# A change to a kernel

A Trainium2 kernel in raw Bass for eight cores. Each change is traced through the code before it is run; then its result is given, and at the end why.

## The inputs

From the reference program:

~~~python
kernel_name = 'mk_adaln_d1_jaxref_r8_c58ec4'
~~~

The reference program's inputs, by name, type and shape, before any split over the cores:

~~~text
L0_attn_x: float32 [8, 512, 128]
L0_attn_wq: float32 [1024, 128]
L0_attn_wk: float32 [1024, 128]
L0_attn_wv: float32 [1024, 128]
L0_attn_wo: float32 [128, 1024]
L0_ffn_g_shared: float32 [128]
L0_ffn_W1_s: float32 [2, 128, 512]
L0_ffn_b1_s: float32 [2, 512]
L0_ffn_W2_s: float32 [2, 512, 128]
L0_ffn_b2_s: float32 [2, 128]
L0_ffn_g_routed: float32 [128]
L0_ffn_W1_r: float32 [8, 128, 512]
L0_ffn_b1_r: float32 [8, 512]
L0_ffn_W2_r: float32 [8, 512, 128]
L0_ffn_b2_r: float32 [8, 128]
L0_ffn_centroids: float32 [128, 8]
L0_c: float32 [8, 128]
L0_wmod: float32 [128, 768]
~~~

## The kernel

This version passes the check below. Parts that the changes do not touch are left out, as marked.

~~~python
from contextlib import ExitStack
import concourse.bass as bass
from concourse import mybir
F32 = mybir.dt.float32
F32R = mybir.dt.float32r
ACT = mybir.ActivationFunctionType
ALU = mybir.AluOpType
AX = mybir.AxisListType
CORES = 8
P = 128
SEQ, C = 512, 128
CHUNKS, DH = 16, 64
PAIRS = CHUNKS // 2
GT = SEQ // CHUNKS
NPOS = GT * CHUNKS
GROUPS = SEQ // GT
QUADS, GQ = SEQ // P, P // GT
IT = NPOS // P
KQ = GQ * IT
TILES = QUADS * KQ
E_S, E_R, HID = 2, 8, 512
E = E_S + E_R
HT = HID // P
TOPK = 2
EPS_LN = 1e-5
EPS_RMS = float(2.0 ** -23)
EULER = 2.718281828459045
RING_S, RING_T, RING_P = 3, 2, 6
RING_H, RING_G, RING_Y, RING_W = 2, 4, 5, 2
EARLY = 7
T_LAG = 5
QK_AT, V_AT, Y_AT = ((1, 3, 8, 11), (0, 3, 8, 11), (0, 3, 8, 11)), ((6, 14), (6, 14), (6, 14)), (12, 14, 15, 15)
QK_OUT, QK_LO, V_OUT = 0, 1, 0
PV_AT = (13, 13, 13, 13, 17, 17, 17, 17)
O_AT = 18
TAIL, LAST_TAIL = 32, 77
LAST_PV, LAST_O, LAST_Y = (69, 73), 74, 77
LAST = 97
HALF_SEQ = SEQ // 2
E_HALVED = 6
HALF_TWO = (0, HALF_SEQ)
UNITS = ([(e, h, t, HALF_SEQ) for t in HALF_TWO for e in range(E_HALVED) for h in range(HT)]
         + [(e, h, 0, SEQ) for e in range(E_HALVED, E - 1) for h in range(HT)]
         + [(E - 1, h, t, HALF_SEQ) for t in HALF_TWO for h in range(HT)])
NU, NA = len(UNITS), E_HALVED * HT
MOD_AT, MOD_STEP, WARM, KEEP_WARM = 2, 2, 6, 1
SPLIT_PLAN = ((9, 33), (34, 38), (39, 43), (44, 45), (46, 48), (49, 51), (52, 53), (54, 56), (68, 73), (82, 83), (84, 88))
SPLIT_SLOTS = [k for first, last in SPLIT_PLAN for k in range(first, last)]
COPY_BEHIND = (1, 2, 5)
FIRST_V_AT, X_AT, Z_AT = (2, 5), 2, 10
GAINS_AT, CENT_AT = (9, 11, 13, 15, 18, 20, 23, 25), 17
A_AT = (66, 67, 69, 72, 74, 76, 76, 77, 77, 77, 78, 78, 78, 79, 79, 79, 82, 82, 82, 82, 85, 85, 87, 88, 89, 90, 91,
        91, 94, 94, 94, 95, 96)
ROUTE_STEP = 13
W2_LAG, END = 4, 9
GATES_AT = 31
SUMS = 1 + E_R
SUM_AT = (34, 48, 51, 52, 53, 56, 63, 64, 69, 71)
FRONT_AT, BACK_AT = (68, 69), 72
ACC_AT = (51, 53, 56, 58, 59)
def end_of(n):
    e = min(n + 1, E - 1)
    return max(u for u in range(NU) if UNITS[u][0] == e and (n != SUMS - 1 or UNITS[u][2] == 0))
def sum_of(e):
    return max(0, e - E_S + 1)
def chain(eng, sem):
    seen = [0]
    def link(ins):
        seen[0] += 1
        ins.then_inc(sem, 1)
        eng.wait_ge(sem, seen[0])
    return link
def program(nc, dram):
    with ExitStack() as ctx:
        sem = lambda name: ctx.enter_context(nc.semaphore(name))
        sb = lambda name, shape, dt=F32: ctx.enter_context(nc.sbuf_tensor("t_" + name, shape, dt))
        psum = lambda name: ctx.enter_context(nc.psum_tensor(name, [P, 512], F32))
# ... lines 78 to 81 left out
        unH, unL = sb("unH", [P, SEQ], F32R), sb("unL", [P, SEQ], F32R)
        wq, wk, wv, wo = (sb(name, [P, CHUNKS * DH]) for name in ("wq", "wk", "wv", "wo"))
        raw = sb("raw", [P, RING_W, 2, HID])
        b1, b2T, cent, g2 = sb("b1", [P, E * HT]), sb("b2T", [P, E]), sb("cent", [P, E_R]), sb("g2", [P, 2])
# ... lines 86 to 92 left out
        Q, KH, KL = (sb(name, [P, 2, GQ, NPOS], F32R) for name in ("Q", "KH", "KL"))
        V = sb("V", [P, 2, GQ, IT, DH])
        prob = sb("prob", [P, RING_P, NPOS])
        PT = sb("PT", [P, GQ, IT, NPOS])
        O = sb("O", [P, PAIRS, P])
# ... lines 98 to 106 left out
        gates = nc.dram_tensor("gates", (E_R, SEQ), F32, kind="Internal").ap()
        GH, GL = KH[:, 1], KL[:, 1]
        acc = PT[:, 3, 3, :]
        def part(n):
            return PT[:, n // IT, n % IT, :]
        w_late = (Q[:, 0], KH[:, 0], KL[:, 0])
        W_PARTS = ("w1H", "w1L", "w2H", "w2L")
        def weights(name, e):
            return w_early[name][:, e, :] if e < EARLY else w_late[e - EARLY][:, W_PARTS.index(name), :]
        bank_s = [psum("bank_s%d" % i) for i in range(RING_S)]
        bank_t = [psum("bank_t%d" % i) for i in range(RING_T)]
        bank_o, bank_qkv, bank_yu = psum("bank_o"), psum("bank_qkv"), psum("bank_yu")
        VW = IT * DH
        ps_y, ps_u = bank_yu[:, 0:C], bank_yu[:, C:2 * C]
        first_k, first_q = (bank_s[0], bank_s[1], bank_s[2], bank_qkv), (bank_yu, bank_o)
        first_v = (bank_t[1][:, 0:VW], bank_t[1][:, VW:2 * VW], bank_o[:, 0:VW], bank_o[:, VW:2 * VW])
        ps_mod, ps_modT, ps_z = bank_yu, bank_t[1][:, 0:2 * P], (bank_t[0], bank_t[0], bank_o, bank_o)
        bank_h, bank_y = (bank_s[0], bank_s[1]), (bank_t[0], bank_t[1], bank_o, bank_s[2], bank_qkv)
        bank_x, bank_back = bank_yu, (bank_yu, bank_t[0])
        c_loaded, small_loaded = sem("c_loaded"), sem("small_loaded")
        wmod_loaded = [sem("wmod_loaded%d" % i) for i in range(2)]
        x_loaded = [sem("x_loaded%d" % q) for q in range(QUADS)]
        wk_loaded = [sem("wk_loaded%d" % i) for i in range(2)]
        wq_loaded, hq_ready, wv_loaded, wo_loaded = sem("wq_loaded"), sem("hq_ready"), sem("wv_loaded"), sem("wo_loaded")
        expert_loaded = [sem("expert_loaded%d" % i) for i in range(RING_W)]
        const_ready, zero_ready, exp_c, silu_ready, modT_done, modT_ready, mod_done, mod_out, wo_ready = map(sem, (
            "const_ready", "zero_ready", "exp_c", "silu_ready", "modT_done", "modT_ready", "mod_done", "mod_out", "wo_ready"))
        mv_ready, rstd_ready, z_ready, zT_done, h_ready = map(sem, (
            "mv_ready", "rstd_ready", "z_ready", "zT_done", "h_ready"))
        first_k_done, qk_done, part_hi, part_lo, k_copied, v_done, first_v_ready, v_ready = map(sem, (
            "first_k_done", "qk_done", "part_hi", "part_lo", "k_copied", "v_done", "first_v_ready", "v_ready"))
        s_done, max_done, exp_done, rden_done, p_scaled, t_done, t_out, pv_done, o_dve, o_act, y_done = map(sem, (
            "s_done", "max_done", "exp_done", "rden_done", "p_scaled", "t_done", "t_out", "pv_done", "o_dve", "o_act",
            "y_done"))
        x_new, mv2_ready, rstd2_ready, u_ready, ms_ready, rr_ready, un_ready, x_out = map(sem, (
            "x_new", "mv2_ready", "rstd2_ready", "u_ready", "ms_ready", "rr_ready", "un_ready", "x_out"))
        unT_done, un_hi, un_lo, logit_done, logit_out, score_exp, cent_ready = map(sem, (
            "unT_done", "un_hi", "un_lo", "logit_done", "logit_out", "score_exp", "cent_ready"))
        w_split, h_done, g_ready, g_hi, g_lo, w2_done, y_gated, acc_done = map(sem, (
            "w_split", "h_done", "g_ready", "g_hi", "g_lo", "w2_done", "y_gated", "acc_done"))
        gate_ready, gT_done, gT_out, gate_out, back_done, res_ready, stored = map(sem, (
            "gate_ready", "gT_done", "gT_out", "gate_out", "back_done", "res_ready", "stored"))
        gates_stored, gate_loaded = sem("gates_stored"), [sem("gate_loaded%d" % i) for i in range(2)]
        dve_chain, pool_chain = sem("dve_chain"), sem("pool_chain")
        HALF = (slice(0, DH), slice(DH, P))
        def wait(eng, s, count):
            if count > 0:
                eng.wait_ge(s, count)
        def by_group(rows, bank):
            return bank[rows, :].rearrange("p (c g t) -> p c g t", c=4, g=GQ)
        def into_groups(buf, rows, par, half, odd):
            v = buf[rows, par, :, :].rearrange("p g (c o t) -> p o c g t", o=2, t=GT)
            return v[:, odd, 4 * half:4 * half + 4]
        def o_half(m, p, odd):
            slot = (2 * p + m) % GQ
            return (O[HALF[odd], :, slot * GT:(slot + 1) * GT],
                    bank_o[HALF[m], :].rearrange("p (c o t) -> p o c t", o=2, t=GT)[:, odd])
        def qk_bank(quad, f):
            return first_q[f - 2] if quad == 0 else bank_qkv
        def v_bank(quad, slot):
            return first_v[slot] if quad == 0 else bank_qkv[:, slot % 2 * VW:(slot % 2 + 1) * VW]
        def tail_quad(k, offset):
            if k == LAST_TAIL + offset:
                return QUADS - 1
            q, r = divmod(k - TAIL - offset, KQ)
            return q if r == 0 and 0 <= q < QUADS - 1 else None
        def out_pair(k):
            if k == LAST_O:
                return GROUPS // 2 - 1
            p, r = divmod(k - O_AT, 8)
            return p if r == 0 and 0 <= p < GROUPS // 2 - 1 else None
        def units_at(k):
            return [u for u, at in enumerate(A_AT) if at == k]
        def y_bank(s, t0):
            return bank_y[(s + (s == SUMS - 1 and t0 > 0)) % RING_Y]
        def g_buffer(u):
            return prob[:, (TILES + u % RING_G) % RING_P, 0:UNITS[u][3]]
        LATE_UNITS = range(len(A_AT), NU + END)
        def pe_qk(pe, quad, f):
            w, half = (wk, wq)[f // 2], f % 2
            if quad == 0:
                pe.wait_ge(wq_loaded, 16)
            else:
                if quad > 1 or f > 1:
                    pe.wait_ge(v_ready, GQ * (quad - 1) + f - f % 2)
                if f % 2:
                    pe.wait_ge(part_lo, 2 * (4 * quad + f))
            pe.wait_ge(*((h_ready, quad + 1) if f < 2 else (hq_ready, quad + 1)))
            for c in range(4):
                pair = 4 * half + c
                mm = pe.matmul(qk_bank(quad, f)[:, c * P:(c + 1) * P], w[:, pair * P:(pair + 1) * P], (hT, hTq)[f // 2][:, quad, :],
                               start=True, stop=True)
            mm.then_inc(qk_done, 1)
        def pe_first_k(pe, n):
            half, odd = divmod(n, 2)
            if odd == 0:
                pe.wait_ge(wk_loaded[half], 16)
            pe.wait_ge(h_ready, 1)
            for c in range(4):
                chunk = 2 * (4 * half + c) + odd
                for m in range(2):
                    mm = pe.matmul(first_k[n][HALF[m], c * P:(c + 1) * P], wk[:, chunk * DH:(chunk + 1) * DH],
                                   hT[:, 0, :], start=True, stop=True, tile_position=(0, m * DH))
            mm.then_inc(first_k_done, 1)
        def pe_v(pe, quad, slot):
            if quad == 0 and slot == 0:
                pe.wait_ge(wv_loaded, 16)
            if quad == 0 and slot == 2:
                pe.wait_ge(part_lo, 8)
            if quad and slot % 2 == 0:
                pe.wait_ge(part_lo, 2 * (4 * quad + slot) + 4)
            rows = wv[:].rearrange("p (a c d) -> p c a d", c=4, d=DH)
            for c in range(4):
                mm = pe.matmul(v_bank(quad, slot)[c * GT:(c + 1) * GT, :], hT[:, quad, slot * GT:(slot + 1) * GT],
                               rows[:, c], start=True, stop=True, tile_position=(0, c * GT))
            mm.then_inc(v_done, 1)
        def pe_score(pe, k):
            if k < TILES:
                quad, kq = divmod(k, KQ)
                par, slot, i = quad % 2, kq // IT, k % IT
                if k == 0:
                    pe.wait_ge(part_lo, 6)
                if k == 2:
                    pe.wait_ge(part_lo, 8)
                if quad and kq == 0:
                    pe.wait_ge(part_lo, 8 * (quad + 1))
                    pe.wait_ge(k_copied, 64 * quad)
                wait(pe, exp_done, k - RING_S + 1)
                for part in (KH, KL):
                    mm = pe.matmul(bank_s[k % RING_S][:], Q[:, par, slot, i * P:(i + 1) * P], part[:, par, slot, :],
                                   start=(part is KH), stop=(part is KL))
                mm.then_inc(s_done, 1)
        def pe_turn(pe, k):
            kt = k - T_LAG
            if 0 <= kt < TILES:
                if kt == 0:
                    pe.wait_ge(h_ready, 2)
                if kt == 1:
                    pe.wait_ge(first_v_ready, 2)
                pe.wait_ge(p_scaled, kt + 1)
                wait(pe, t_out, kt - RING_T + 1)
                for a in range(IT):
# ... lines 249 to 251 left out
        def pe_values(pe, k):
            quad, kq = divmod(k, KQ)
            if quad + 1 < QUADS and kq in V_AT[quad]:
                for slot in range(2):
                    pe_v(pe, quad + 1, 2 * V_AT[quad].index(kq) + slot)
        def pe_products(pe, k):
            for j, at in enumerate(PV_AT):
                p, r = divmod(k - at, 8)
                if r == 0 and 0 <= p < GROUPS // 2 - 1:
                    pe_pv(pe, p, j)
                if k == LAST_PV[j // IT]:
                    pe_pv(pe, GROUPS // 2 - 1, j)
        def pe_project(pe, k):
            quad, kq = divmod(k, KQ)
            if quad + 1 < QUADS and kq in QK_AT[quad]:
                pe_qk(pe, quad + 1, QK_AT[quad].index(kq))
        def pe_out(pe, k):
            quad, kq = k // KQ - 1, k % KQ
            last = k == LAST_Y
            if last:
                quad = QUADS - 1
            elif not (kq in Y_AT and 0 <= quad < QUADS - 1):
                return
            if last or kq == Y_AT[0]:
                pe.wait_ge(o_dve, 4 * (quad + 1))
                pe.wait_ge(o_act, 4 * (quad + 1))
                wait(pe, logit_out, quad)
                pe.wait_ge(wo_ready, 2)
            for c in range(PAIRS):
                if last or kq == Y_AT[c // 2]:
                    mm = pe.matmul(ps_y, O[:, c, :], wo[:, c * C:(c + 1) * C], start=(c == 0), stop=(c == PAIRS - 1),
                                   skip_group_check=True)
            if last or kq == Y_AT[-1]:
                mm.then_inc(y_done, 1)
        def pe_tail(pe, k):
# ... lines 287 to 292 left out
            if quad is not None:
                if quad == 0:
                    pe.wait_ge(cent_ready, 1)
                pe.wait_ge(un_lo, quad + 1)
                cols = slice(quad * P, (quad + 1) * P)
                for n, (un, ce) in enumerate(((unH, centH), (unL, centH), (unH, centL))):
                    mm = pe.matmul(ps_u[:, 0:E_R], un[:, cols], ce[:], start=(n == 0), stop=(n == 2),
                                   skip_group_check=True)
                mm.then_inc(logit_done, 1)
        def pe_slot(pe, k):
            pe_values(pe, k)
            pe_score(pe, k)
            pe_turn(pe, k)
            pe_out(pe, k)
            pe_project(pe, k)
            pe_products(pe, k)
            pe_tail(pe, k)
            for u in units_at(k):
                pe_unit(pe, u)
        def pe_pv(pe, p, j):
            half, a = divmod(j, IT)
            cols = slice(half * NPOS // 2, (half + 1) * NPOS // 2)
            if a == 0:
                pe.wait_ge(t_out, 8 * p + IT + 2 * (half + 1))
            if j == 0:
                pe.wait_ge(*((v_ready, 2 * p + 2 - GQ) if p > 1 else (first_v_ready, GQ)))
                pe.wait_ge(h_ready, QUADS)
                wait(pe, o_dve, 2 * p)
                wait(pe, o_act, 2 * p)
            for m in range(2):
                g = 2 * p + m
                mm = pe.matmul(bank_o[HALF[m], cols], V[:, (g // GQ) % 2, g % GQ, a, :], PT[:, g % GQ, a, cols],
                               start=(a == 0), stop=(a == IT - 1), tile_position=(0, m * DH), skip_group_check=True)
            if j == 7:
                mm.then_inc(pv_done, 1)
        def pe_unit(pe, u):
# ... lines 329 to 348 left out
            if 0 <= v < NU:
# ... lines 350 to 358 left out
                if first and t0 == 0:
                    wait(pe, y_gated, s - RING_Y + 1)
                elif first and s == SUMS - 1:
                    wait(pe, y_gated, s - RING_Y + 2)
                if h == 0:
# ... lines 364 to 370 left out
        BACK_ROWS = (acc, part(SUMS - 3), part(SUMS - 2), part(SUMS - 1))
        def back_at(q):
            return bank_back[q // 2][:, q % 2 * P:(q % 2 + 1) * P]
        def pe_back(pe, half, rows):
            for n in rows:
                if n == 0:
                    pe.wait_ge(acc_done, SUMS - 4)
                    pe.wait_ge(y_gated, SUMS - 3)
                if n == 1:
                    pe.wait_ge(y_gated, SUMS - 2)
                if n == 2:
                    pe.wait_ge(y_gated, SUMS - 1)
                if n == 3:
                    pe.wait_ge(y_gated, SUMS + half)
                for q in range(2 * half, 2 * half + 2):
                    mm = pe.matmul(back_at(q), BACK_ROWS[n][:, q * P:(q + 1) * P], ident[:],
                                   start=(n == 0 and q % 2 == 0), stop=(n == 3), is_transpose=True, skip_group_check=True)
                if n == 3:
                    mm.then_inc(back_done, 1)
        def act_qk(act, quad, f):
            for odd in range(2):
                act.wait_ge(qk_done, 4 * quad + f - 1)
                act.activation(into_groups((KH, Q)[f // 2], HALF[0], quad % 2, f % 2, odd),
                               by_group(HALF[odd], qk_bank(quad, f)), ACT.Copy).then_inc(part_hi, 1)
        def act_score(act, k):
            if k < TILES:
                act.wait_ge(max_done, k + 1)
                wait(act, t_done, k - RING_P + 1)
                r = k % RING_P
                act.activation(prob[:, r, :], bank_s[k % RING_S][:], ACT.Exp, bias=nmax[:, r:r + 1],
                               accum_out=den[:, r:r + 1]).then_inc(exp_done, 1)
        def act_project(act, k):
            quad, kq = divmod(k - QK_OUT, KQ)
            if 0 <= quad and quad + 1 < QUADS and kq in QK_AT[quad]:
                act_qk(act, quad + 1, QK_AT[quad].index(kq))
        def act_turn(act, k):
            kt = k - T_LAG
            if 0 <= kt < TILES:
                g, i = divmod(kt, IT)
                act.wait_ge(t_done, kt + 1)
                if i == 0:
                    wait(act, pv_done, g // 2 - 1)
                act.activation(PT[:, g % GQ, :, i * P:(i + 1) * P],
                               bank_t[kt % RING_T][:].rearrange("p (a q) -> p a q", a=IT), ACT.Copy).then_inc(t_out, 1)
        def act_out(act, k):
            p = out_pair(k)
            if p is not None:
                act.wait_ge(pv_done, p + 1)
                wait(act, y_done, p // 2)
                for odd in range(2):
                    o, sums = o_half(1, p, odd)
                    act.activation(o, sums, ACT.Copy).then_inc(o_act, 1)
        def act_first_k(act, n):
            act.wait_ge(first_k_done, n + 1)
            act.activation(into_groups(KH, slice(0, P), 0, *divmod(n, 2)), by_group(slice(0, P), first_k[n]), ACT.Copy
                           ).then_inc(part_hi, 1)
        def act_first_v(act, slot):
            act.wait_ge(v_done, slot - slot % 2 + 2)
            act.activation(V[:, 0, slot, :, :], v_bank(0, slot).rearrange("p (a d) -> p a d", d=DH), ACT.Copy
                           ).then_inc(first_v_ready, 1)
        def act_slot(act, k):
# ... lines 432 to 440 left out
            if quad is not None:
                act.wait_ge(unT_done, quad + 1)
                act.activation(unH[:, quad * P:(quad + 1) * P], ps_u, ACT.Copy).then_inc(un_hi, 1)
            if k == TILES + 1:
                act.preload_act_table_set("gelu_and_others")
            for u in units_at(k):
                act_unit(act, u)
        def act_unit(act, u):
# ... lines 449 to 453 left out
                wait(act, g_lo, u - RING_G + 1)
                b = e * HT + h
                act.activation(g_buffer(u), bank_h[u % RING_H][:, 0:n], ACT.Gelu, bias=b1[:, b:b + 1]
                               ).then_inc(g_ready, 1)
            v = u - 1
            if 0 <= v < NU:
                n = UNITS[v][3]
                if v == 0:
                    act.wait_ge(s_done, TILES)
                wait(act, w2_done, v - RING_G + 1)
                act.wait_ge(g_ready, v + 1)
                act.activation(GH[:, v % RING_G, 0:n], g_buffer(v), ACT.Copy).then_inc(g_hi, 1)
            if u == GATES_AT + 1:
                act.wait_ge(gT_done, 1)
                act.activation(gT[0:E_R, :], bank_x[0:E_R, :], ACT.Copy).then_inc(gT_out, 1)
        def dve_qk(dve, quad, f, odd):
            dve.wait_ge(part_hi, 2 * (4 * quad + f) + odd + 1)
            hi, lo = ((KH, KL), (Q, Q))[f // 2]
            dve.tensor_tensor(into_groups(lo, HALF[f // 2], quad % 2, f % 2, odd), by_group(HALF[odd], qk_bank(quad, f)),
                              into_groups(hi, HALF[0], quad % 2, f % 2, odd), ALU.subtract).then_inc(part_lo, 1)
        def dve_first_k(dve, n):
            dve.wait_ge(part_hi, n + 1)
            dve.tensor_tensor(into_groups(KL, slice(0, P), 0, *divmod(n, 2)), by_group(slice(0, P), first_k[n]),
                              into_groups(KH, slice(0, P), 0, *divmod(n, 2)), ALU.subtract).then_inc(part_lo, 1)
        def dve_v(dve, quad, slot):
            dve.wait_ge(v_done, GQ * quad + slot - slot % 2 + 2)
            wait(dve, pv_done, 2 * (quad - 2) + slot // 2 + 1)
            dve.tensor_copy(V[:, quad % 2, slot, :, :], v_bank(quad, slot).rearrange("p (a d) -> p a d", d=DH)
                            ).then_inc(v_ready, 1)
        def dve_slot(dve, link, k):
            p = out_pair(k)
            if p is not None:
                dve.wait_ge(pv_done, p + 1)
                wait(dve, y_done, p // 2)
                for odd in range(2):
                    o, sums = o_half(0, p, odd)
                    dve.tensor_copy(o, sums).then_inc(o_dve, 1)
            if k < TILES:
                r = k % RING_P
                dve.wait_ge(s_done, k + 1)
                dve.tensor_reduce(nmax[:, r:r + 1], bank_s[k % RING_S][:], AX.X, ALU.max, negate=True
                                  ).then_inc(max_done, 1)
            quad, kq = divmod(k - V_OUT, KQ)
            if 0 <= quad and quad + 1 < QUADS and kq in V_AT[quad]:
                for slot in range(2):
                    dve_v(dve, quad + 1, 2 * V_AT[quad].index(kq) + slot)
            quad, kq = divmod(k - QK_LO, KQ)
            if 0 <= quad and quad + 1 < QUADS and kq in QK_AT[quad]:
                for odd in range(2):
                    dve_qk(dve, quad + 1, QK_AT[quad].index(kq), odd)
            if 1 <= k <= TILES:
                r = (k - 1) % RING_P
                dve.wait_ge(exp_done, k)
                dve.reciprocal(rden[:, r:r + 1], den[:, r:r + 1]).then_inc(rden_done, 1)
            dve_tail(dve, link, k)
            for u in units_at(k):
                dve_unit(dve, u)
        def dve_mod(dve, link, step):
            g, gc = mod[:, 0:4:3, :], modT[:, 2:3]
            if step == 0:
                dve.wait_ge(mod_out, 2)
                dve.tensor_scalar(sign[:], g, 0.0, 2.0, ALU.is_ge, ALU.mult)
                link(dve.tensor_scalar(signT[:], gc, 0.0, 2.0, ALU.is_ge, ALU.mult))
            if step == 1:
                dve.tensor_scalar(sign[:], sign[:], -1.0, None, ALU.add)
# ... lines 519 to 527 left out
            if step in (6, 7):
                if step == 6:
                    dve.wait_ge(wo_loaded, 16)
                w = wo[:].rearrange("p (a c) -> p a c", c=C)[:, (step - 6) * PAIRS // 2:(step - 5) * PAIRS // 2]
                dve.tensor_tensor(w, w, mod[:, 0, :].unsqueeze(1).to_broadcast([P, PAIRS // 2, C]), ALU.mult
                                  ).then_inc(wo_ready, 1)
        def dve_tail(dve, link, k):
# ... lines 535 to 543 left out
            if quad is not None:
                dve.wait_ge(rstd2_ready, quad + 1)
                link(dve.tensor_scalar(uq[:], xq[:], mv2[:, 0:1], rstd2[:], ALU.subtract, ALU.mult))
                link(dve.tensor_tensor(uq[:], uq[:], mod[:, 2, :], ALU.mult))
                dve.tensor_tensor(uq[:], uq[:], mod[:, 1, :], ALU.add).then_inc(u_ready, 1)
# ... lines 549 to 554 left out
            if quad is not None:
                cols = slice(quad * P, (quad + 1) * P)
                dve.wait_ge(un_hi, quad + 1)
                dve.tensor_tensor(unL[:, cols], ps_u, unH[:, cols], ALU.subtract).then_inc(un_lo, 1)
            quad = tail_quad(k, 10)
            if quad is not None:
# ... lines 561 to 588 left out
        def dve_unit(dve, u):
# ... lines 590 to 595 left out
            if u in ACC_AT:
                s = ACC_AT.index(u) + 1
                dve.wait_ge(y_gated, s + 1)
                wait(dve, acc_done, s - 1)
                dve.tensor_tensor(acc, part(0) if s == 1 else acc, part(s), ALU.add).then_inc(acc_done, 1)
            if u in SUM_AT:
                n = SUM_AT.index(u)
# ... lines 603 to 605 left out
                dve.wait_ge(w2_done, end_of(n) + 1)
                out, y = part(s)[:, cols], y_bank(s, cols.start)[:, cols]
                if s == 0:
                    ins = dve.tensor_scalar(out, y, b2s[:], modT[:, 2:3], ALU.add, ALU.mult)
                else:
                    dve.wait_ge(gate_out, s)
                    ins = dve.scalar_tensor_tensor(out=out, in0=y, scalar=b2T[:, E_S + s - 1:E_S + s], in1=out,
                                                   op0=ALU.add, op1=ALU.mult)
                ins.then_inc(y_gated, 1)
        def dve_back(dve, half):
            quads = slice(2 * half, 2 * half + 2)
            dve.wait_ge(back_done, half + 1)
            dve.tensor_tensor(x[:, quads, :], bank_back[half][:, 0:HALF_SEQ].rearrange("p (q c) -> p q c", c=C),
                              x[:, quads, :], ALU.add).then_inc(res_ready, 1)
        def split_step(pool, i):
# ... lines 621 to 624 left out
            if step == 0:
                pool.wait_ge(expert_loaded[e % RING_W], 32 * (e // RING_W + 1))
                k = 0 if e < E_S else 1
                split_link(pool.tensor_scalar(w1, w1, g2[:, k:k + 1], 1.0, ALU.mult, ALU.mult))
            if step == 1:
                split_link(pool.tensor_scalar(weights("w1H", e), w1, 1.0, 0.0, ALU.mult, ALU.add))
            if step == 2:
                pool.tensor_tensor(weights("w1L", e), w1, weights("w1H", e), ALU.subtract).then_inc(w_split, 1)
            if step == 3:
                split_link(pool.tensor_scalar(weights("w2H", e), w2, 1.0, 0.0, ALU.mult, ALU.add))
            if step == 4:
                pool.tensor_tensor(weights("w2L", e), w2, weights("w2H", e), ALU.subtract).then_inc(w_split, 1)
        pool_links = []
        def split_link(ins):
            pool_links[0](ins)
        def pool_slot(pool, k):
# ... lines 641 to 655 left out
                pool.tensor_tensor(rr[:], rr[:], minus_half[:], ALU.pow).then_inc(rr_ready, 1)
                pool_links[0](pool.tensor_tensor(gu[:], uq[:], mod[:, 3, :], ALU.mult))
                pool.tensor_tensor(x[:, quad, :], xq[:], gu[:], ALU.add).then_inc(x_out, 1)
            quad = tail_quad(k, 11)
            if quad is not None:
                pool.wait_ge(logit_out, quad + 1)
                pool.tensor_tensor(score[:, quad, :], euler[:], neg_logit[:, quad, :], ALU.pow).then_inc(score_exp, 1)
            if k in SPLIT_SLOTS:
                split_step(pool, SPLIT_SLOTS.index(k))
        def load_expert(eng, e):
            w1, w2, i = ("w1s", "w2s", e) if e < E_S else ("w1r", "w2r", e - E_S)
            done = expert_loaded[e % RING_W]
            eng.dma_start(raw[:, e % RING_W, 0, :], dram[w1][i]).then_inc(done, 16)
            eng.dma_start(raw[:, e % RING_W, 1, :].rearrange("p (h c) -> p h c", h=HT),
                          dram[w2][i].rearrange("(h p) c -> p h c", p=P)).then_inc(done, 16)
        def copy_keys(sp, quad):
            for half in range(2):
                for buf, ready in ((KH, part_hi), (KL, part_lo)):
                    sp.wait_ge(ready, 2 * (4 * quad + half) + 2)
                    cols = slice(8 * half * GT, 8 * (half + 1) * GT)
                    sp.dma_start(buf[HALF[1], quad % 2, :, cols].bitcast(F32),
                                 buf[HALF[0], quad % 2, :, cols].bitcast(F32)).then_inc(k_copied, 16)
        block = ctx.enter_context(nc.Block())
        @block.sync
        def _(sp):
            xr = dram["x"].rearrange("(q p) c -> p q c", p=P)
            sp.dma_start(x[:, 0, :], xr[:, 0, :]).then_inc(x_loaded[0], 16)
            sp.dma_start(wmod[:, 0:2 * C], dram["wmod"][:, 0:2 * C]).then_inc(wmod_loaded[0], 16)
            for i in range(2):
                cols = slice(i * 4 * P, (i + 1) * 4 * P)
                sp.dma_start(wk[:, cols], dram["wkT"][:, cols]).then_inc(wk_loaded[i], 16)
            sp.dma_start(wq[:], dram["wqT"]).then_inc(wq_loaded, 16)
            for q in range(1, QUADS):
                sp.dma_start(x[:, q, :], xr[:, q, :]).then_inc(x_loaded[q], 16)
            sp.dma_start(wv[:], dram["wvT"]).then_inc(wv_loaded, 16)
            sp.dma_start(wmod[:, 2 * C:], dram["wmod"][:, 2 * C:]).then_inc(wmod_loaded[1], 16)
            for name, t in (("cent", cent), ("g2", g2), ("b1", b1), ("b2T", b2T)):
                sp.dma_start(t[:], dram[name]).then_inc(small_loaded, 16)
            sp.dma_start(wo[:], dram["woT"]).then_inc(wo_loaded, 16)
            sp.wait_ge(mod_done, 2)
            for e in range(E):
                if e >= RING_W:
                    sp.wait_ge(w_split, 2 * (e - RING_W + 1))
                load_expert(sp, e)
                if e in COPY_BEHIND:
                    copy_keys(sp, COPY_BEHIND.index(e) + 1)
            sp.wait_ge(gT_out, 1)
            sp.dma_start(gates, gT[0:E_R, :]).then_inc(gates_stored, 16)
            sp.wait_ge(gates_stored, 16)
            for s in range(1, SUMS):
                sp.dma_start(part(s), gates[s - 1, :].partition_broadcast(P)).then_inc(gate_loaded[(s - 1) // 4], 16)
            out = dram["out"].rearrange("(q p) c -> p q c", p=P)
            for i in range(2):
                half = slice(i * QUADS // 2, (i + 1) * QUADS // 2)
                sp.wait_ge(res_ready, i + 1)
                sp.dma_start(out[:, half, :], x[:, half, :]).then_inc(stored, 16)
            sp.wait_ge(stored, 32)
        @block.tensor
        def _(pe):
            pe.wait_ge(zero_ready, 1)
            for i in range(WARM):
                pe.matmul(bank_s[0][:, 0:P], uq[:], uq[:], start=True, stop=True)
            pe.wait_ge(silu_ready, 1)
            pe.wait_ge(wmod_loaded[0], 16)
            for k in range(2):
                mm = pe.matmul(ps_modT[:, k * P:(k + 1) * P], wmod[:, k * C:(k + 1) * C], scB[:], start=True, stop=True)
            mm.then_inc(modT_done, 1)
            pe.wait_ge(const_ready, 1)
            pe.wait_ge(z_ready, 1)
            pe.transpose(ps_z[0][:, 0:P], hT[:, 0, :], ident[:]).then_inc(zT_done, 1)
            for i in range(KEEP_WARM):
                pe.matmul(bank_s[0][:, 0:P], uq[:], uq[:], start=True, stop=True)
            for n in range(4):
                pe_first_k(pe, n)
            for f in range(2, 4):
                pe_qk(pe, 0, f)
            pe.wait_ge(z_ready, 2)
            pe.transpose(ps_z[1][:, P:2 * P], hT[:, 1, :], ident[:]).then_inc(zT_done, 1)
            for k in range(LAST):
                pe_slot(pe, k)
                if k == Z_AT:
                    pe.wait_ge(z_ready, QUADS)
                    pe.wait_ge(first_v_ready, GQ)
                    for q in range(2, QUADS):
                        mm = pe.transpose(ps_z[q][:, q * P:(q + 1) * P], hT[:, q, :], ident[:])
                    mm.then_inc(zT_done, 1)
                if k in FIRST_V_AT:
                    for slot in range(2):
                        pe_v(pe, 0, 2 * FIRST_V_AT.index(k) + slot)
                if k == MOD_AT:
                    pe.wait_ge(wmod_loaded[1], 16)
                    pe.matmul(ps_mod[:], scB[:], wmod[:, 2 * C:6 * C], start=True, stop=True).then_inc(mod_done, 1)
                if k == MOD_AT + MOD_STEP:
                    pe.wait_ge(mod_out, 1)
                    pe.matmul(ps_mod[:, 0:1], wmod[:, 5 * C:6 * C], scB[:, 0:1], start=True, stop=True).then_inc(mod_done, 1)
            for u in LATE_UNITS:
                for half in range(2):
                    if u == FRONT_AT[half]:
                        pe.wait_ge(gT_out, 1)
                        pe_back(pe, half, (0, 1))
                if u == BACK_AT:
                    pe_back(pe, 0, (2, 3))
                pe_unit(pe, u)
            pe_back(pe, 1, (2, 3))
        @block.scalar
        def _(act):
            act.preload_act_table_set("exp_and_others")
            act.dma_start(cT[:], dram["cT"]).then_inc(c_loaded, 16)
            act.wait_ge(c_loaded, 16)
            act.activation(ec[:], cT[:], ACT.Exp, scale=-1.0).then_inc(exp_c, 1)
            act.wait_ge(modT_ready, 1)
            def modulated(q):
                act.wait_ge(zT_done, min(q, 2) + 1)
                act.activation(hT[:, q, :], ps_z[q][:, q * P:(q + 1) * P], ACT.Identity, scale=modT[:, 1:2],
                               bias=modT[:, 0:1]).then_inc(h_ready, 1)
            modulated(0)
            for n in range(4):
                act_first_k(act, n)
            for f in range(2, 4):
                act_qk(act, 0, f)
            modulated(1)
            for k in range(LAST):
                act_slot(act, k)
                if k in FIRST_V_AT:
                    for slot in range(2):
                        act_first_v(act, 2 * FIRST_V_AT.index(k) + slot)
                if k == Z_AT:
                    for q in range(2, QUADS):
                        modulated(q)
                if k == MOD_AT:
                    act.wait_ge(mod_done, 1)
                    act.activation(mod[:].rearrange("p k c -> p (k c)"), ps_mod[:], ACT.Copy).then_inc(mod_out, 1)
                if k == MOD_AT + MOD_STEP:
                    act.wait_ge(mod_done, 2)
                    act.activation(modT[:, 2:3], ps_mod[:, 0:1], ACT.Copy).then_inc(mod_out, 1)
            for u in LATE_UNITS:
                act_unit(act, u)
        @block.vector
        def _(dve):
            link = chain(dve, dve_chain)
            def statistics(q):
                dve.wait_ge(x_loaded[q], 16)
                wait(dve, mv_ready, q)
                link(dve.bn_stats(stats[:], x[:, q, :]))
                dve.bn_aggr(mv[:, q, :], stats[:]).then_inc(mv_ready, 1)
            dve.memset(uq[:], 0.0).then_inc(zero_ready, 1)
            statistics(0)
            dve.wait_ge(exp_c, 1)
            link(dve.tensor_scalar(ec[:], ec[:], 1.0, None, ALU.add))
            link(dve.reciprocal(ec[:], ec[:]))
            dve.tensor_tensor(scB[:], ec[:].to_broadcast([P, P]), cT[:].to_broadcast([P, P]), ALU.mult
                              ).then_inc(silu_ready, 1)
            dve.wait_ge(rstd_ready, 1)
            dve.tensor_scalar(hT[:, 0, :], x[:, 0, :], mv[:, 0, 0:1], rstd[:, 0:1], ALU.subtract, ALU.mult
                              ).then_inc(z_ready, 1)
            dve.wait_ge(modT_done, 1)
            dve.tensor_copy(modT[:, 0:1], ps_modT[:, 0:1])
            dve.tensor_scalar(modT[:, 1:2], ps_modT[:, P:P + 1], 1.0, None, ALU.add).then_inc(modT_ready, 1)
            dve_first_k(dve, 0)
            dve_first_k(dve, 1)
            statistics(1)
            dve_first_k(dve, 2)
            dve_first_k(dve, 3)
            for f in range(2, 4):
                for odd in range(2):
                    dve_qk(dve, 0, f, odd)
            for k in range(LAST):
                dve_slot(dve, link, k)
                if k == X_AT:
                    for q in range(2, QUADS):
                        statistics(q)
                if k in GAINS_AT:
                    dve_mod(dve, link, GAINS_AT.index(k))
                if k == CENT_AT:
                    dve.wait_ge(small_loaded, 64)
                    link(dve.tensor_copy(centH[:], cent[:]))
                    dve.tensor_tensor(centL[:], cent[:], centH[:], ALU.subtract).then_inc(cent_ready, 1)
                    dve.tensor_tensor(b2s[:], b2T[:, 0:1], b2T[:, 1:2], ALU.add)
            for u in LATE_UNITS:
                if u == BACK_AT:
                    dve_back(dve, 0)
                dve_unit(dve, u)
            dve_back(dve, 1)
        @block.gpsimd
        def _(pool):
            link = chain(pool, pool_chain)
            pool_links.append(link)
            link(pool.memset(ident[:], 0.0))
            pool.affine_select(out=ident[:], in_=ident[:], compare_op=ALU.not_equal, fill=1.0, base=0,
                               pattern=[[-1, P]], channel_multiplier=1).then_inc(const_ready, 1)
            link(pool.memset(minus_half[:], -0.5))
            def scaled(q):
                pool.wait_ge(h_ready, q + 1)
                pool.tensor_scalar(hTq[:, q, :], hT[:, q, :], float(DH) ** -0.5, 1.0, ALU.mult, ALU.mult
                                   ).then_inc(hq_ready, 1)
            def deviation(q):
                pool.wait_ge(mv_ready, q + 1)
                link(pool.tensor_scalar(rstd[:, q:q + 1], mv[:, q, 1:2], EPS_LN, 1.0, ALU.add, ALU.mult))
                return pool.tensor_tensor(rstd[:, q:q + 1], rstd[:, q:q + 1], minus_half[:], ALU.pow)
            def normalized(q):
                link(deviation(q))
                pool.tensor_scalar(hT[:, q, :], x[:, q, :], mv[:, q, 0:1], rstd[:, q:q + 1], ALU.subtract, ALU.mult
                                   ).then_inc(z_ready, 1)
            deviation(0).then_inc(rstd_ready, 1)
            scaled(0)
            normalized(1)
            scaled(1)
            link(pool.memset(lower[:], 1.0))
            pool.affine_select(out=lower[:], in_=lower[:], compare_op=ALU.is_gt, fill=0.0, base=0,
                               pattern=[[1, E_R], [-1, E_R]], channel_multiplier=0)
            pool.memset(euler[:], EULER)
            for k in range(LAST):
                pool_slot(pool, k)
                if k == X_AT:
                    for q in range(2, QUADS):
                        normalized(q)
                if k == Z_AT + 1:
                    for q in range(2, QUADS):
                        scaled(q)
            for s in range(1, SUMS):
                if s % 4 == 1:
                    pool.wait_ge(gate_loaded[s // 4], 64)
                pool.tensor_scalar(part(s), part(s), modT[:, 2:3], 1.0, ALU.mult, ALU.mult).then_inc(gate_out, 1)
def kernel(L0_attn_x, L0_attn_wq, L0_attn_wk, L0_attn_wv, L0_attn_wo, L0_ffn_g_shared, L0_ffn_W1_s, L0_ffn_b1_s,
           L0_ffn_W2_s, L0_ffn_b2_s, L0_ffn_g_routed, L0_ffn_W1_r, L0_ffn_b1_r, L0_ffn_W2_r, L0_ffn_b2_r,
           L0_ffn_centroids, L0_c, L0_wmod):
    import numpy as np
    import concourse.bacc as bacc
    from concourse.bass_utils import run_bass_kernel_spmd
    a = lambda v: np.asarray(v)
    shared = {
        "wqT": a(L0_attn_wq).T, "wkT": a(L0_attn_wk).T, "wvT": a(L0_attn_wv).T,
        "woT": a(L0_attn_wo).T.reshape(PAIRS, P, C).transpose(1, 0, 2).reshape(P, PAIRS * C),
        "wmod": a(L0_wmod),
        "g2": np.stack([a(L0_ffn_g_shared), a(L0_ffn_g_routed)], axis=1),
        "w1s": a(L0_ffn_W1_s), "w2s": a(L0_ffn_W2_s), "w1r": a(L0_ffn_W1_r), "w2r": a(L0_ffn_W2_r),
        "b1": np.concatenate([a(L0_ffn_b1_s), a(L0_ffn_b1_r)]).reshape(E * HT, P).T,
        "b2T": np.concatenate([a(L0_ffn_b2_s), a(L0_ffn_b2_r)]).T, "cent": a(L0_ffn_centroids),
    }
    shared = {k + "_dram": np.ascontiguousarray(v) for k, v in shared.items()}
    rows, cond = a(L0_attn_x), a(L0_c)
    maps = [dict(shared, x_dram=np.ascontiguousarray(rows[b]), cT_dram=np.ascontiguousarray(cond[b:b + 1].T))
            for b in range(CORES)]
    nc = bacc.Bacc("TRN2", target_bir_lowering=False, num_devices=1)
    dram = {k[:-5]: nc.dram_tensor(k, v.shape, F32, kind="ExternalInput").ap() for k, v in maps[0].items()}
    dram["out"] = nc.dram_tensor("out_dram", (SEQ, C), F32, kind="ExternalOutput").ap()
    program(nc, dram)
    r = run_bass_kernel_spmd(nc, maps, core_ids=list(range(CORES)))
    return np.stack([r.results[b]["out_dram"] for b in range(CORES)])
~~~

## The check

Each version is built for the chip and then run in the instruction-level simulator with its race detector on. The run must end, and the outputs must be finite and agree with the reference within bounds. A version can fail by a data race, a semaphore race, a deadlock, NaN or inf, wrong values, a read of memory that it has not written, or a refusal by the build. The simulator fills memory that was never written with NaN and refuses most reads of bytes that still belong to an earlier tile.

## Change 1, to the kernel above

~~~diff
--- before.py
+++ after.py
@@ -155,8 +155,13 @@
         def by_group(rows, bank):
             return bank[rows, :].rearrange("p (c g t) -> p c g t", c=4, g=GQ)
         def into_groups(buf, rows, par, half, odd):
-            v = buf[rows, par, :, :].rearrange("p g (c o t) -> p o c g t", o=2, t=GT)
+            v = buf[rows, par, :, :].rearrange("p g (o c t) -> p o c g t", o=2, t=GT)
             return v[:, odd, 4 * half:4 * half + 4]
+        COPIES, KEY_COPIES = 24, 16
+        def staged(f, lo):
+            return PT[:, 2 + f // 2, 2 * (f % 2) + lo, :].bitcast(F32R)
+        def staged_groups(f, lo):
+            return staged(f, lo).rearrange("p (g c t) -> p c g t", g=GQ, t=GT)
         def o_half(m, p, odd):
             slot = (2 * p + m) % GQ
             return (O[HALF[odd], :, slot * GT:(slot + 1) * GT],
@@ -224,13 +229,11 @@
             if k < TILES:
                 quad, kq = divmod(k, KQ)
                 par, slot, i = quad % 2, kq // IT, k % IT
-                if k == 0:
-                    pe.wait_ge(part_lo, 6)
-                if k == 2:
-                    pe.wait_ge(part_lo, 8)
+                if k < 2:
+                    pe.wait_ge(part_lo, 6 + 2 * k)
                 if quad and kq == 0:
                     pe.wait_ge(part_lo, 8 * (quad + 1))
-                    pe.wait_ge(k_copied, 64 * quad)
+                    pe.wait_ge(k_copied, COPIES * 16 + 64 * (quad - 1))
                 wait(pe, exp_done, k - RING_S + 1)
                 for part in (KH, KL):
                     mm = pe.matmul(bank_s[k % RING_S][:], Q[:, par, slot, i * P:(i + 1) * P], part[:, par, slot, :],
@@ -388,6 +391,10 @@
                 if n == 3:
                     mm.then_inc(back_done, 1)
         def act_qk(act, quad, f):
+            if quad == 1:
+                act.wait_ge(qk_done, 3 + f)
+                act.activation(staged_groups(f, 0), by_group(slice(0, P), bank_qkv), ACT.Copy).then_inc(part_hi, 2)
+                return
             for odd in range(2):
                 act.wait_ge(qk_done, 4 * quad + f - 1)
                 act.activation(into_groups((KH, Q)[f // 2], HALF[0], quad % 2, f % 2, odd),
@@ -410,6 +417,10 @@
                 act.wait_ge(t_done, kt + 1)
                 if i == 0:
                     wait(act, pv_done, g // 2 - 1)
+                if (g, i) == (2, 0):
+                    act.wait_ge(k_copied, KEY_COPIES * 16)
+                if (g, i) == (3, 0):
+                    act.wait_ge(k_copied, COPIES * 16)
                 act.activation(PT[:, g % GQ, :, i * P:(i + 1) * P],
                                bank_t[kt % RING_T][:].rearrange("p (a q) -> p a q", a=IT), ACT.Copy).then_inc(t_out, 1)
         def act_out(act, k):
@@ -466,6 +477,10 @@
             if u == GATES_AT + 1:
                 act.wait_ge(gT_done, 1)
                 act.activation(gT[0:E_R, :], bank_x[0:E_R, :], ACT.Copy).then_inc(gT_out, 1)
+        def dve_staged(dve, f):
+            dve.wait_ge(part_hi, 2 * (GQ + f) + 2)
+            dve.tensor_tensor(staged_groups(f, 1), by_group(slice(0, P), bank_qkv), staged_groups(f, 0), ALU.subtract
+                              ).then_inc(part_lo, 2)
         def dve_qk(dve, quad, f, odd):
             dve.wait_ge(part_hi, 2 * (4 * quad + f) + odd + 1)
             hi, lo = ((KH, KL), (Q, Q))[f // 2]
@@ -499,8 +514,11 @@
                     dve_v(dve, quad + 1, 2 * V_AT[quad].index(kq) + slot)
             quad, kq = divmod(k - QK_LO, KQ)
             if 0 <= quad and quad + 1 < QUADS and kq in QK_AT[quad]:
-                for odd in range(2):
-                    dve_qk(dve, quad + 1, QK_AT[quad].index(kq), odd)
+                if quad == 0:
+                    dve_staged(dve, QK_AT[0].index(kq))
+                else:
+                    for odd in range(2):
+                        dve_qk(dve, quad + 1, QK_AT[quad].index(kq), odd)
             if 1 <= k <= TILES:
                 r = (k - 1) % RING_P
                 dve.wait_ge(exp_done, k)
@@ -668,13 +686,23 @@
             eng.dma_start(raw[:, e % RING_W, 0, :], dram[w1][i]).then_inc(done, 16)
             eng.dma_start(raw[:, e % RING_W, 1, :].rearrange("p (h c) -> p h c", h=HT),
                           dram[w2][i].rearrange("(h p) c -> p h c", p=P)).then_inc(done, 16)
+        def place_staged(sp):
+            for f in range(4):
+                for lo, ready in ((0, part_hi), (1, part_lo)):
+                    sp.wait_ge(ready, 2 * (GQ + f) + 2)
+                    buf = Q if f > 1 else (KH, KL)[lo]
+                    for rows in (HALF[lo:lo + 1] if f > 1 else HALF):
+                        for odd in range(2):
+                            cols = slice((8 * odd + 4 * (f % 2)) * GT, (8 * odd + 4 * (f % 2) + 4) * GT)
+                            sp.dma_start(buf[rows, 1, :, cols].bitcast(F32), staged(f, lo)[HALF[odd], :].bitcast(F32)
+                                         .rearrange("p (g n) -> p g n", g=GQ)).then_inc(k_copied, 16)
         def copy_keys(sp, quad):
             for half in range(2):
                 for buf, ready in ((KH, part_hi), (KL, part_lo)):
                     sp.wait_ge(ready, 2 * (4 * quad + half) + 2)
-                    cols = slice(8 * half * GT, 8 * (half + 1) * GT)
-                    sp.dma_start(buf[HALF[1], quad % 2, :, cols].bitcast(F32),
-                                 buf[HALF[0], quad % 2, :, cols].bitcast(F32)).then_inc(k_copied, 16)
+                    v = buf[:, quad % 2, :, :].bitcast(F32).rearrange("p g (o n) -> p g o n", o=2)
+                    cols = slice(4 * half * GT, 4 * (half + 1) * GT)
+                    sp.dma_start(v[HALF[1], :, :, cols], v[HALF[0], :, :, cols]).then_inc(k_copied, 16)
         block = ctx.enter_context(nc.Block())
         @block.sync
         def _(sp):
@@ -697,7 +725,9 @@
                 if e >= RING_W:
                     sp.wait_ge(w_split, 2 * (e - RING_W + 1))
                 load_expert(sp, e)
-                if e in COPY_BEHIND:
+                if e == COPY_BEHIND[0]:
+                    place_staged(sp)
+                elif e in COPY_BEHIND:
                     copy_keys(sp, COPY_BEHIND.index(e) + 1)
             sp.wait_ge(gT_out, 1)
             sp.dma_start(gates, gT[0:E_R, :]).then_inc(gates_stored, 16)
@@ -883,8 +913,9 @@
     import concourse.bacc as bacc
     from concourse.bass_utils import run_bass_kernel_spmd
     a = lambda v: np.asarray(v)
+    paired = lambda w: a(w).T.reshape(C, 2, PAIRS, DH).transpose(0, 2, 1, 3).reshape(C, CHUNKS * DH)
     shared = {
-        "wqT": a(L0_attn_wq).T, "wkT": a(L0_attn_wk).T, "wvT": a(L0_attn_wv).T,
+        "wqT": paired(L0_attn_wq), "wkT": paired(L0_attn_wk), "wvT": a(L0_attn_wv).T,
         "woT": a(L0_attn_wo).T.reshape(PAIRS, P, C).transpose(1, 0, 2).reshape(P, PAIRS * C),
         "wmod": a(L0_wmod),
         "g2": np.stack([a(L0_ffn_g_shared), a(L0_ffn_g_routed)], axis=1),
~~~

### Trace

**1. The diff, hunk by hunk.**
- `into_groups`: split `(c o t)` becomes `(o c t)`. Chunk (odd, c) goes to position 8·odd + c. New `staged(f, lo)` = `PT[:, 2 + f // 2, 2 * (f % 2) + lo, :]`, with `COPIES = 24`, `KEY_COPIES = 16`.
- `pe_score`: `part_lo` waits are 6 at k=0 and 8 at k=1. The `k_copied` wait is 384 + 64(quad-1).
- `act_qk`: quad 1 writes one 128-partition staging slice, `part_hi` +2.
- `act_turn`: `k_copied` waits of 256 at (2,0) and 384 at (3,0).
- `dve_staged`: low part into staging, `part_lo` +2. `dve_slot` calls it for quad 1.
- `place_staged` on SP: DMAs from staging into KH, KL, Q parity 1. `copy_keys` gets new columns.
- Host: wq and wk columns permuted by `paired`.

**2. Do the permuted weights match the positions?** `reshape(C, 2, PAIRS, DH).transpose(0, 2, 1, 3)` puts original chunk 8o+p at column chunk 2p+o. `pe_first_k` reads column chunk 2(4half+c)+odd, which is original chunk 8·odd+4half+c. `into_groups` stores it at position 8·odd+4half+c. The order is natural, as before, so V, O and wo need no change.

**3. Early score waits.** `part_lo` reaches 4 after the first keys, 6 after Q f=2 and 8 after f=3. Tile k=0 reads Q positions 0..127, chunks 0-3 (f=2, odd 0): 6 covers it. Tile k=1 reads chunks 4-7 (f=3, odd 0): 8 covers it. Tiles 2 and 3 follow in PE order. DVE makes all eight increments before its slot loop, so no cycle arises.

**4. Quad 1 counts.** `qk_done` is 2 after quad 0, and f=0 brings 3: `act.wait_ge(qk_done, 3 + f)` fits. `part_hi` is 8 after quad 0, then 10, 12, 14, 16. `dve_staged` waits 2(4+f)+2 = 10, 12, 14, 16. `part_lo` follows 10..16. PE's reuse of `bank_qkv` for f=1 waits `part_lo` 10, V slot 0 waits 12, f=3 waits 14, V slot 2 waits 16. f=2 waits `v_ready` 2, after the V copies. Each overwrite of the bank is covered.

**5. Shapes of the staged copies.** Staging is laid out (g, c, t), and `by_group` gives (c, g, t), matched by `p (g c t) -> p c g t`. Source `staged[HALF[odd]]` is [64, 4, 128]; destination columns (8·odd + 4(f%2))·32 of width 128 give [64, 4, 128]. For f>1, `HALF[lo:lo+1]` sends hi to the lower rows and lo to the upper rows of Q, as `dve_qk` did. Keys go to both halves. DVE's subtract takes one PSUM and one SBUF input, both starting at partition 0. All legal.

**6. Number of DMAs.** Keys: 2 f × 2 lo × 2 rows × 2 odd = 16. Queries: 2 × 2 × 1 × 2 = 8. The total 24 × 16 = 384 agrees with PE's wait at k=16. Quads 2 and 3 add 64 each, giving 448 and 512, which the formula asks for.

**7. Is the wait for 256 unambiguous?** At kt=8 (k=13) ACT runs `act.wait_ge(k_copied, KEY_COPIES * 16)` and then overwrites `PT[:, 2, :, 0:128]`, the slices the sixteen key DMAs read. All 24 DMAs increment the one semaphore. The question is whether an f=2 DMA can increment before the last f=1 DMA has finished.
- f=1 is projected at k=3. SP then issues its eight DMAs.
- f=2 is projected at k=8. SP passes `sp.wait_ge(ready, 2 * (GQ + f) + 2)` with 14 and issues at once.
- SP waits only on `part_hi` and `part_lo`. `pe_qk(1, 2)` waits `v_ready` 2 and `hq_ready` 2, ACT waits `qk_done` 5, DVE waits `part_hi` 14. None depends on `k_copied`.
- f=3 at k=11 is the same. So up to 384 can be in flight when ACT asks for 256.

Eight query DMAs contribute up to 128. The value 256 can therefore be met with, for instance, one key DMA unfinished and one query DMA done. Could the single SP queue order them? The Trainium skill's DMA page states that completion is not FIFO per issuing engine, and that with two DMAs in flight on one semaphore a wait for the earlier one can pass on the later one's increments. The queue does not close the question.

**8. Consequence of step 7.** If the wait passes early, ACT's write of `PT[:, 2, ...]` is unordered with the DMA still reading it. The primary defect is in the wait itself; the data conflict follows from it. The distance from k=3 to k=8 makes it unlikely in time, but no semaphore enforces it.

**9. The other `k_copied` waits.** The 384 wait at (3,0) and PE's wait at k=16 need every one of the 24 DMAs. Quad 2's `copy_keys` needs `part_hi` 18, produced from `pe_project` at k=16, after PE's own 384 wait in `pe_score`. Those increments cannot precede it. Quad 3's come from k=32, after PE's wait for 448. These close, and only the 256 wait is partial with later increments free to arrive.

**10. Deadlock check.** SP reaches `place_staged` after loading experts 0 and 1, which need only `mod_done` 2 (k=4). ACT's wait at k=13 needs data from k≤3, and its wait at k=17 needs data from k≤11. PE's wait at k=16 is likewise behind. No cycle.

**11. `copy_keys`.** v is [.., 4, 2, 256] with columns 4·half·32 onward, width 128, both o values: exactly the chunks `into_groups` wrote for f = half. `part_hi` 2(4q+half)+2 covers both odds. Parts of `act_slot`, `pe_turn` and `dve_tail` are left out and carry no printed `k_copied` wait.

**12. Weighing.** Layout, counts and values agree, and the final copy waits are whole. The one open fault is the 256 wait in `act_turn`: f=2 and f=3 increments can meet it while f=1 copies are outstanding, on possible schedules rather than certain ones. A detector that checks orders rather than times should report it at that wait as a semaphore race, ahead of the derived data race on `PT[:, 2]`.

Verdict before the run: it fails with a semaphore race (chance of passing: 14 in 100).

### Result

The version failed with a semaphore race.

~~~text
SemaphoreRace: Activation (I-1937) waits for semaphore $134 k_copied >= 256, which can be met by SP (I-73) (incremented it to 16), SP (I-74) (incremented it to 32), SP (I-75) (incremented it to 48), SP (I-76) (incremented it to 64), SP (I-78) (incremented it to 80), SP (I-79) (incremented it to 96), SP (I-80) (incremented it to 112), SP (I-81) (incremented it to 128), SP (I-83) (incremented it to 144), SP (I-84) (incremented it to 160), SP (I-85) (incremented it to 176), SP (I-86) (incremented it to 192), SP (I-88) (incremented it to 208), SP (I-89) (incremented it to 224), SP (I-90) (incremented it to 240), SP (I-91) (incremented it to 256) and also by SP (I-78) (incremented it to 80), SP (I-79) (incremented it to 96), SP (I-80) (incremented it to 112), SP (I-81) (incremented it to 128), SP (I-83) (incremented it to 144), SP (I-84) (incremented it to 160), SP (I-85) (incremented it to 1
~~~

## Trying a fix

Step 7 found it. Activation's wait for k_copied >= 256 in act_turn counts sixteen key DMAs, but eight query DMAs increment the same semaphore unordered with either. The message, cut inside its second list, shows that list skipping I-73 to I-76. Query copies need their own semaphore; waiting for 384 there would stall keys' slots on queries.

~~~diff
--- before.py
+++ after.py
@@ -149,4 +149,5 @@
         gates_stored, gate_loaded = sem("gates_stored"), [sem("gate_loaded%d" % i) for i in range(2)]
         dve_chain, pool_chain = sem("dve_chain"), sem("pool_chain")
+        q_copied = sem("q_copied")
         HALF = (slice(0, DH), slice(DH, P))
         def wait(eng, s, count):
@@ -158,5 +159,5 @@
             v = buf[rows, par, :, :].rearrange("p g (o c t) -> p o c g t", o=2, t=GT)
             return v[:, odd, 4 * half:4 * half + 4]
-        COPIES, KEY_COPIES = 24, 16
+        QUERY_COPIES, KEY_COPIES = 8, 16
         def staged(f, lo):
             return PT[:, 2 + f // 2, 2 * (f % 2) + lo, :].bitcast(F32R)
@@ -234,5 +235,6 @@
                 if quad and kq == 0:
                     pe.wait_ge(part_lo, 8 * (quad + 1))
-                    pe.wait_ge(k_copied, COPIES * 16 + 64 * (quad - 1))
+                    pe.wait_ge(k_copied, KEY_COPIES * 16 + 64 * (quad - 1))
+                    pe.wait_ge(q_copied, QUERY_COPIES * 16)
                 wait(pe, exp_done, k - RING_S + 1)
                 for part in (KH, KL):
@@ -421,5 +423,5 @@
                     act.wait_ge(k_copied, KEY_COPIES * 16)
                 if (g, i) == (3, 0):
-                    act.wait_ge(k_copied, COPIES * 16)
+                    act.wait_ge(q_copied, QUERY_COPIES * 16)
                 act.activation(PT[:, g % GQ, :, i * P:(i + 1) * P],
                                bank_t[kt % RING_T][:].rearrange("p (a q) -> p a q", a=IT), ACT.Copy).then_inc(t_out, 1)
@@ -696,5 +698,5 @@
                             cols = slice((8 * odd + 4 * (f % 2)) * GT, (8 * odd + 4 * (f % 2) + 4) * GT)
                             sp.dma_start(buf[rows, 1, :, cols].bitcast(F32), staged(f, lo)[HALF[odd], :].bitcast(F32)
-                                         .rearrange("p (g n) -> p g n", g=GQ)).then_inc(k_copied, 16)
+                                         .rearrange("p (g n) -> p g n", g=GQ)).then_inc(q_copied if f > 1 else k_copied, 16)
         def copy_keys(sp, quad):
             for half in range(2):
~~~

Sixteen key DMAs give k_copied exactly 256, and eight query DMAs give q_copied 128. Later k_copied increments follow PE's waits for 256 and then 320, so every wait counts a closed set. PT[:, 2] is read by key DMAs only and PT[:, 3] by query DMAs only. One more semaphore is used. A second fault hidden behind this one, in the new layout or in a left-out line, remains the main risk, but the printed counts and shapes agree. Chance of passing: 88 in 100.

The patched version passed the check.

The pass bears out, in the simulator, that no uncounted increment can meet either wait: `q_copied` at 128 is its whole total, and `k_copied` at 256 is the total of the sixteen key copies of quad 1, to which quads 2 and 3 add 64 each only after PE's own waits. The patched version was not run on a chip. It cures the fault at the cost of one semaphore and keeps all of the change. No other printed wait needs mending. The forecast's "`PT[:, 2]` is read by key DMAs only" holds among the DMAs alone: `dve_staged` and `pe_pv` read it too.

## Why change 1 failed

When the increments that a wait counts are those of DMAs, as here, an increment that it does not count is safe only when it is ordered after the wait or after the increments that it counts; the message applies that rule. Here the 128 of the eight query copies are ordered after neither: SP issues them without waiting for the key copies or for ACT's wait. The printed part of the message ends before it reaches them, so it is the code that names them. The Trainium skill's DMA page gives the ground: completion is not FIFO per issuing engine. Before the change only PE waited on `k_copied`, for whole quad totals, and each next quad's copies came after that wait. On a chip an early pass would let ACT overwrite `PT[:, 2, ...]` while a key copy still reads it, putting wrong values into KH or KL. Not run, and improbable in time.

The trace in hindsight. Step 7 decided it, with the count of step 6 and the ordering of the later waits in step 9, which hold. The result agrees with step 7 that issue from one SP queue does not order the completions of its DMAs. Step 8's derived data conflict on `PT[:, 2]` does not appear in the printed message, and the patched version does not have it, since ACT there waits for every key copy. The passing run also supports steps 2 to 6, 10 and 11 on layout, shapes and deadlock, in the simulator only.

To carry over. When new DMAs share one semaphore and a consumer waits for only the first part of their total, check that each later DMA's increment is ordered after that wait or after the increments that the wait counts; if it is ordered after neither, issue order on one queue does not make the partial count mean the first DMAs.
